# A change to a kernel

A Trainium2 kernel in Tile. Each change is traced through the code before it is run; then its result is given, and at the end why.

## The inputs

From the reference program:

~~~python
kernel_name = 'mk_conv_attn_hybrid_d2_conv_nchw128_9bfef1'
~~~

The reference program's inputs, by name, type and shape:

~~~text
x: float32 [4, 128, 64, 64]
L0_conv_seed_tok_w: float32 [8, 128]
L0_conv_seed_tok_b: float32 [8]
L0_conv_seed_detok_w: float32 [128, 8]
L0_conv_seed_detok_b: float32 [128]
L0_conv_sm_in_w: float32 [66, 8]
L0_conv_sm_in_b: float32 [66]
L0_conv_sm_conv_w: float32 [48, 3]
L0_conv_sm_conv_b: float32 [48]
L0_conv_sm_A_log: float32 [2]
L0_conv_sm_D: float32 [2]
L0_conv_sm_dt_bias: float32 [2]
L0_conv_sm_rms_w: float32 [16]
L0_conv_sm_out_w: float32 [8, 16]
L0_conv_cm_in_w: float32 [2, 196, 16]
L0_conv_cm_in_b: float32 [2, 196]
L0_conv_cm_conv_w: float32 [2, 160, 3]
L0_conv_cm_conv_b: float32 [2, 160]
L0_conv_cm_A_log: float32 [2, 4]
L0_conv_cm_D: float32 [2, 4]
L0_conv_cm_dt_bias: float32 [2, 4]
L0_conv_cm_rms_w: float32 [2, 32]
L0_conv_cm_out_w: float32 [2, 16, 32]
L0_conv_cross_W: float32 [8, 8]
L0_conv_norm1_w: float32 [128]
L0_conv_norm1_b: float32 [128]
L0_conv_norm2_w: float32 [128]
L0_conv_norm2_b: float32 [128]
L0_conv_fc1_w: float32 [256, 128]
L0_conv_fc1_b: float32 [256]
L0_conv_dw_w: float32 [256, 1, 3, 3]
L0_conv_dw_b: float32 [256]
L0_conv_fc2_w: float32 [128, 256]
L0_conv_fc2_b: float32 [128]
L0_conv_skip_scale: float32 [1]
L1_attn_Wq: float32 [128, 128]
L1_attn_bq: float32 [128]
L1_attn_Wk: float32 [128, 128]
L1_attn_bk: float32 [128]
L1_attn_Wv: float32 [128, 128]
L1_attn_bv: float32 [128]
L1_attn_gamma: float32 [128]
L1_attn_beta: float32 [128]
L1_attn_Wo: float32 [128, 128]
L1_attn_bo: float32 [128]
L1_ffn_router_w: float32 [128, 8]
L1_ffn_router_b: float32 [8]
L1_ffn_expert_w: float32 [8, 128, 128]
L1_ffn_expert_b: float32 [8, 128]
~~~

## The kernel

This version passes the check below. Parts that the changes do not touch are left out, as marked.

~~~python
from contextlib import ExitStack
from itertools import islice
import numpy as np
import concourse.bass as bass
import concourse.tile as tile
from concourse import mybir
from concourse.masks import make_identity
F32 = mybir.dt.float32
F32R = mybir.dt.float32r
U32 = mybir.dt.uint32
AF = mybir.ActivationFunctionType
ALU = mybir.AluOpType
AX = mybir.AxisListType
ENG = mybir.EngineType
PSUM = bass.MemoryType.PSUM
NBATCH, C, IMG = 4, 128, 64
L = IMG * IMG
LB = 512
NBLK = L // LB
Q = 64
NT = LB // Q
NU = NT // 2
NHEAD, HD = 4, 32
NEXP = 8
E_BUFS = 4
LNEXP = "natural_log_exp_and_others"
class Spec:
    def __init__(self, nh, n, nl, row0, rows):
        self.nh, self.n, self.nl = nh, n, nl
        self.row0, self.rows = row0, rows
        self.ng = nl // 4
        self.np = nl // 2
        self.di = nh * 8
        self.iB, self.iC, self.ix, self.iz, self.idt = 0, 384, 768, 1344, 1536
        self.nw = 1536 + 128 * self.np
SEED = Spec(nh=2, n=16, nl=4, row0=32, rows=8)
CASC = Spec(nh=4, n=64, nl=8, row0=16, rows=16)
MCOLS = ["bz", "bx", "bB", "bC", "wx0", "wx1", "wx2", "wB0", "wB1", "wB2", "wC0", "wC1",
         "wC2", "cx", "cB", "cC", "D", "rms", "bdt", "dtb", "alog"]
def pack_mamba(s, in_w, in_b, conv_w, conv_b, A_log, D, dt_bias, rms_w, out_w):
    di, n = s.di, s.n
    W = np.zeros((4, 2, 16, s.nw), np.float32)
# ... lines 43 to 47 left out
    def col(at, n):
        return slice(at, at + n)
# ... lines 50 to 67 left out
    W = W.reshape(128, -1)
    def put(name, stride, v):
        for o in range(0, 128, stride):
            cols[o:o + len(v), MCOLS.index(name)] = v
# ... lines 72 to 83 left out
def cat(parts):
    at, where, arrays = 0, {}, []
    for name, a in parts:
        a = np.asarray(a, np.float32).reshape(a.shape[0], -1)
        if a.shape[0] < 128:
            a = np.concatenate([a, np.zeros((128 - a.shape[0], a.shape[1]), np.float32)])
        where[name] = (at, at + a.shape[1])
        arrays.append(a)
        at += a.shape[1]
    return np.ascontiguousarray(np.concatenate(arrays, 1)), where
def constants():
# ... lines 95 to 104 left out
    parts = [
# ... lines 106 to 109 left out
        ("iota", np.tile(np.arange(NEXP), (128, 1))),
        ("reset", np.tile(np.arange(LB) % Q != 0, (128, 1))),
# ... lines 112 to 128 left out
    def lk(name):
        return np.asarray(a["L0_conv_" + name])
    def at(name):
        return np.asarray(a["L1_attn_" + name])
    def fk(name):
        return np.asarray(a["L1_ffn_" + name])
# ... lines 135 to 140 left out
    tok = np.zeros((128, 32), np.float32)
# ... lines 142 to 168 left out
    def __init__(self, t, where):
        self.t, self.where = t, where
    def __call__(self, name, rows=None):
        lo, hi = self.where[name]
        return self.t[:, lo:hi] if rows is None else self.t[rows, lo:hi]
class Shared:
    def __init__(self, nc, const, ident, eps, fix):
        self.nc, self.const, self.ident, self.eps = nc, const, ident, eps
        self.xp = []
        for i in range(4):
            xp = fix.tile([128, 2, 8, 48], F32, name=f"xp{i}")
            nc.gpsimd.memset(xp, 0.0)
            self.xp.append(xp)
        self.turn = 0
    def wide(self, name):
        return self.psd.tile([128, 2, LB], F32, tag="d", name=name)
def run(*gens):
    live = [[g, 0, n] for g, n in gens]
    while live:
        e = min(live, key=lambda e: (e[1] + 1) / e[2])
        try:
            next(e[0])
            e[1] += 1
        except StopIteration:
            live.remove(e)
def taps(x4, p, k):
    return x4[:, p, k:k + LB].rearrange("p (c u l) -> p c u l", c=2, l=Q)
def paired(d):
    return d.rearrange("p (u c l) -> p c u l", c=2, l=Q)
class Mamba:
    def __init__(self, sh, spec, name, w, cols, fix):
        self.sh, self.s, self.name = sh, spec, name
        nc, s = sh.nc, spec
        wc = fix.tile([128, 128 * s.ng + len(MCOLS)], F32, name="wc_" + name)
# ... lines 203 to 205 left out
        self.W = sh.wp.tile([128, 2048], F32R, tag="W", name="W_" + name)
        lo = slice(64, 128)
        for at in range(0, s.nw, LB):
            to = min(at + LB, s.nw)
            raw = sh.work.tile([128, 2, LB], F32, tag="e", bufs=E_BUFS, name="raw")[:, :, 0:to - at]
# ... lines 211 to 213 left out
            W = self.W[:, at:to]
            nc.vector.tensor_copy(W, raw[:, 0, :])
            nc.vector.tensor_sub(W[lo], raw[lo, 0, :], W[lo].bitcast(F32))
        self.bdt = fix.tile([128, 1], F32, name="bdt_" + name)
        nc.vector.tensor_add(self.bdt, self.col("bdt"), self.col("dtb"))
        self.A = fix.tile([128, 1], F32, name="A_" + name)
        nc.scalar.activation(self.A, self.col("alog"), AF.Exp)
        nc.vector.tensor_scalar(self.A, self.A, -1.0, None, ALU.mult)
        self.bias = {}
        for kind in "xBC":
            bs = fix.tile([128, 3], F32, name=f"bias{kind}_{name}")
# ... lines 225 to 229 left out
        self.halo = fix.tile([128, s.np, 2], F32, name="halo_" + name)
    def w(self, at):
        return self.W[:, at:at + 128]
    def col(self, name):
        i = MCOLS.index(name)
        return self.cols[:, i:i + 1]
    def reset(self):
        nc, s = self.sh.nc, self.s
        self.first = True
        nc.gpsimd.memset(self.halo, 0.0)
        self.last = self.sh.work.tile([128, s.np * 32], F32, tag="last_" + self.name, name="last0_" + self.name)
        nc.gpsimd.memset(self.last, 0.0)
    def silu(self, out, d, kind, first):
        nc, bs = self.sh.nc, self.bias[kind]
        nc.scalar.activation(out, d, AF.Silu, bias=bs[:, 2:3])
        if first:
            for i in range(2):
                nc.scalar.activation(out[:, :, i:i + 1], d[:, :, i:i + 1], AF.Silu, bias=bs[:, i:i + 1])
    PREP = 7
    def prep(self, it, hl):
        sh, s, nc = self.sh, self.s, self.sh.nc
        big, work, const = sh.big, sh.work, sh.const
# ... lines 252 to 255 left out
        x4 = big.tile([128, npr, LB + 2], F32R, tag="x4", name="x4")
# ... lines 257 to 273 left out
        u = work.tile([128, LB], F32, tag="u", bufs=1, name="u")
        nc.scalar.activation(u, pd, AF.Abs, bias=self.bdt)
        rl = work.tile([128, LB], F32, tag="rl", bufs=1, name="rl")
        nc.scalar.activation(rl, pd, AF.Relu, bias=self.bdt)
        yield
        nc.scalar.activation(u, u, AF.Exp, scale=-1.0)
        w1 = work.tile([128, LB], F32, tag="w1", bufs=1, name="w1")
        nc.vector.tensor_scalar(w1, u, 1.0, None, ALU.add)
        yield
        sd = work.tile([128, LB], F32, tag="sd", bufs=1, name="sd")
# ... lines 284 to 289 left out
        acs = work.tile([128, LB], F32, tag="acs", bufs=3, name="acs")
# ... lines 291 to 296 left out
        nc.scalar.activation(u, u, AF.Exp, scale=const("s_side"))
        nc.vector.tensor_mul(sd, sd, u)
        cde = work.tile([128, NT + 2], F32, tag="cde", name="cde")
# ... lines 300 to 303 left out
        cdx = work.tile([128, 16, NT + 2], F32, tag="cdx", bufs=1, name="cdx")
# ... lines 305 to 310 left out
        cds = work.tile([128, 16, NT + 2], F32, tag="cds", name="cds")
        nc.vector.tensor_copy(cds[:, 0:n, :].rearrange("p a t -> p (a t)"), pd)
        it["cds"] = cds
        pt = sh.ps("pt_sd").rearrange("s (u r) -> s u r", r=128)
# ... lines 315 to 317 left out
        for U in range(NU // 2):
            sdT = work.tile([128, ng, 8, 8], F32, tag="sdT", bufs=4, name="sdT")
# ... lines 320 to 324 left out
    FRONT = 8
    def front(self, it):
        sh, s, nc = self.sh, self.s, self.sh.nc
        big, work, const = sh.big, sh.work, sh.const
# ... lines 329 to 331 left out
        def rhs(p, k):
            return taps(x4, p, k)
        zs = big.tile([128, NU, ng, 2 * Q], F32, tag="zs", bufs=2, name="zs")
        xs = big.tile([128, NU, ng, 2 * Q], F32, tag="xs", bufs=1, name="xs")
        Bc = big.tile([128, npr, LB], F32, tag="Bc", bufs=1, name="Bc")
        Cc = big.tile([128, npr, LB], F32, tag="Cc", bufs=1, name="Cc")
        def by_tile(t):
            return t.rearrange("p u g x -> p g u x")
# ... lines 340 to 370 left out
        y = big.tile([128, NU, ng, 2 * Q], F32, tag="y", bufs=2, name="y")
        nc.scalar.activation(by_tile(y), d[:, 0:ng, :].rearrange("p g (u x) -> p g u x", u=NU), AF.Exp)
        cd = work.tile([128, 2, 16, 8, NU], F32, tag="cd", bufs=1, name="cd")
# ... lines 374 to 378 left out
        def pair(ap, u):
            return ap[:, 2 * u * Q:2 * (u + 1) * Q]
        gms, bTs, xds, xps = [], [], [], []
        for U in range(NU // 2):
# ... lines 383 to 387 left out
            bT = work.tile([128, 2, npr, 128], F32, tag="bT", name="bT")
# ... lines 389 to 396 left out
            xd = work.tile([128, ng, 8, 32], F32, tag="xd", name="xd")
# ... lines 398 to 420 left out
            gm = work.tile([128, 2, 2, 2, ng * Q], F32, tag="gm", bufs=4, name="gm")
# ... lines 422 to 428 left out
        S = sh.wide("ps_st").rearrange("p c (x u) -> p c x u", u=NU)[:, :, 0:m, :]
# ... lines 430 to 439 left out
        st = work.tile([128, 2, m, NU], F32, tag="st", bufs=1, name="st_" + self.name)
        prev = self.last
        for c in range(2):
            before = prev.rearrange("p (a d) -> p a d", d=8) if c == 0 else (
                st[:, 0, :, NU - 1].rearrange("p (a d) -> p a d", d=8))
            if c == 1 or not first:
                inj = work.tile([128, 16, 8], F32, tag="inj", bufs=1, name="inj")
# ... lines 447 to 452 left out
        self.last = work.tile([128, s.np * 32], F32, tag="last_" + self.name, name="last_" + self.name)
# ... lines 454 to 471 left out
    BACK = 13
    def back(self, it, out):
        sh, s, nc = self.sh, self.s, self.sh.nc
        work, const, ng = sh.work, sh.const, s.ng
# ... lines 476 to 479 left out
        def exponentials(u):
            U, i = divmod(u, 2)
            if i == 0:
                a3 = acs3[:, u:u + 2]
                rt = work.tile([128, 4, 2, 2, Q], F32, tag="rt", bufs=1, name="rt")
# ... lines 485 to 487 left out
                lt = work.tile([128, ng, 2, 2, Q], F32, tag="lt", bufs=1, name="lt")
# ... lines 489 to 502 left out
            for k in range(2):
                e = work.tile([128, 2, 4, ng * Q], F32, tag="e", bufs=E_BUFS, name="e")
                nc.scalar.activation(e.rearrange("s j h x -> s j (h x)"), ds[k][:, :, 0:256 * ng], AF.Exp)
                es[u].append(e)
        def within(u):
            U, i = divmod(u, 2)
            py = sh.psy.tile([128, 2, LB], F32, tag="y", name="py")
# ... lines 510 to 546 left out
        nc.scalar.activation(y, d, AF.Ln, bias=sh.eps, scale=4.0 / s.nh)
        nc.scalar.activation(y, y, AF.Exp, scale=-0.5)
# ... lines 549 to 557 left out
def rsqrt(nc, out, in_, eps):
    nc.scalar.activation(out, in_, AF.Ln, bias=eps)
    nc.scalar.activation(out, out, AF.Exp, scale=-0.5)
def layer_norm(nc, pool, ps, avg, out, x, eps, tag):
    pm = ps("ps_mean")
    nc.tensor.matmul(pm, lhsT=avg, rhs=x, start=True, stop=True)
    nc.vector.tensor_sub(out, x, pm)
    r = pool.tile([128, LB], F32, tag=tag, name="ln_r")
    nc.scalar.activation(r, out, AF.Square)
    pv = ps("ps_var")
    nc.tensor.matmul(pv, lhsT=avg, rhs=r, start=True, stop=True)
    r = pool.tile([128, LB], F32, tag=tag, name="ln_r")
    rsqrt(nc, r, pv, eps)
    nc.vector.tensor_mul(out, out, r)
    return r, pv
def group_norm(nc, const, fix, tmp, ps, x, eps):
    mean = fix.tile([128, NBATCH], F32, name="gn_mean")
    var = fix.tile([128, NBATCH], F32, name="gn_var")
    for b in range(NBATCH):
        xb = tmp.tile([128, L], F32, tag="gnx", name="gnx")
        (nc.sync if b % 2 == 0 else nc.scalar).dma_start(out=xb, in_=x[b])
        st = tmp.tile([128, NBLK, 6], F32, tag="bn", name="bn")
        for k in range(NBLK):
            nc.vector.bn_stats(st[:, k, :], xb[:, k * LB:(k + 1) * LB])
        mv = tmp.tile([128, 2], F32, tag="mv", name="mv")
# ... lines 583 to 587 left out
    shift = fix.tile([128, NBATCH], F32, name="gn_shift")
# ... lines 589 to 594 left out
    scale = fix.tile([128, NBATCH], F32, name="gn_scale")
# ... lines 596 to 598 left out
def blk(k):
    return slice(k * LB, (k + 1) * LB)
def layer0(tc, T, td, const, ident, eps, where, batches):
    nc = tc.nc
    with ExitStack() as ctx:
        fix = ctx.enter_context(tc.tile_pool(name="fix0", bufs=1))
        psw = ctx.enter_context(tc.tile_pool(name="psw", bufs=2, space=PSUM))
        dram = ctx.enter_context(tc.tile_pool(name="dram0", bufs=1, space=bass.MemoryType.DRAM))
        def ps(name):
            return psw.tile([128, LB], F32, tag="w", name=name)
        pbt = fix.tile(list(T["pb"].shape), F32, name="pb")
        nc.gpsimd.dma_start(out=pbt, in_=T["pb"])
        P = Cols(pbt, where["pb"])
        sh = Shared(nc, const, ident, eps, fix)
        with tc.tile_pool(name="gn", bufs=2) as tmp:
            lo, hi = where["const"]["grp"]
            grp = tmp.tile([128, 128], F32, name="grp")
            nc.gpsimd.dma_start(out=grp, in_=T["const"][:, lo:hi])
            scale, shift = group_norm(nc, lambda name: grp, fix, tmp, ps, T["x"], eps)
        h1 = [fix.tile([128, 10, 66], F32, name=f"h1_{i}") for i in range(2)]
        for t in h1:
            nc.gpsimd.memset(t, 0.0)
        wmix = fix.tile([128, 8, 16], F32, name="wmix")
        with tc.tile_pool(name="mixing", bufs=1) as tmp:
            ws = tmp.tile([128, 8], F32, name="ws")
            m = tmp.tile([128, 1], F32, name="ws_m")
            nc.vector.tensor_reduce(m, P("cross"), AX.X, ALU.max, negate=True)
            s = tmp.tile([128, 1], F32, name="ws_s")
# ... lines 627 to 631 left out
        bias2 = fix.tile([128, 1], F32, name="bias2")
        nc.vector.tensor_add(bias2, P("n2b"), P("detok_b"))
        work = ctx.enter_context(tc.tile_pool(name="work", bufs=2))
        big = ctx.enter_context(tc.tile_pool(name="big", bufs=2))
        sh.work, sh.big, sh.ps = work, big, ps
        sh.wp = ctx.enter_context(tc.tile_pool(name="wp", bufs=2))
        sh.psd = ctx.enter_context(tc.tile_pool(name="psd", bufs=2, space=PSUM))
        sh.psy = ctx.enter_context(tc.tile_pool(name="psy", bufs=1, space=PSUM))
        gfd = dram.tile([128, L], F32, name="gfd")
        def load(b, k):
            xin = work.tile([128, LB], F32, tag="xg", bufs=3, name="xin")
            nc.sync.dma_start(out=xin, in_=T["x"][b, :, blk(k)])
            return xin
        def normed(b, k):
            xg = load(b, k)
            nc.vector.tensor_scalar(xg, xg, scale[:, b:b + 1], shift[:, b:b + 1], ALU.mult, ALU.add)
            return xg
        def halves(x):
            hl = dram.tile([2, 128, LB], F32, tag="hl", bufs=8, name="hl")
            hi = work.tile([128, LB], F32R, tag="hi", bufs=1, name="hi")
            nc.scalar.copy(hi, x)
            lo = work.tile([128, LB], F32R, tag="lo", bufs=1, name="lo")
            nc.vector.tensor_sub(lo, x, hi.bitcast(F32))
            for i, t in enumerate((hi, lo)):
                nc.sync.dma_start(out=hl[i], in_=t.bitcast(F32))
            return hl
        mamba = {}
        def branch(name):
            if name not in mamba:
                mamba[name] = Mamba(sh, SEED if name == "seed" else CASC, name, T["w_" + name], T["c_" + name], fix)
            return mamba[name]
        class Seed:
            def __init__(self, k):
                self.k, self.i, self.last = k, None, False
            def prep(self):
# ... lines 667 to 673 left out
                    nc.tensor.matmul(pg[32 * b:32 * b + 32, :], lhsT=P("tok"), rhs=normed(b, k),
                                     start=True, stop=True)
                g = work.tile([128, LB], F32, tag="xg", bufs=3, name="g")
# ... lines 677 to 682 left out
            def done(self, po):
                gf = self.ys
                nc.vector.tensor_add(gf, po, gf)
                nc.sync.dma_start(out=gfd[:, blk(self.k)], in_=gf)
            def front(self):
                return self.m.front(self.it)
            def before(self):
                return gfd[:, blk(self.k)]
            def back(self):
                if self.i != 0:
                    self.ys = work.tile([128, LB], F32, tag="ys", name="ys")
                    nc.sync.dma_start(out=self.ys, in_=self.before())
                return self.m.back(self.it, self.done)
        sums, mids = {}, {}
        class Cascade(Seed):
            def __init__(self, b, i, k):
                self.b, self.i, self.k = b, i, k
                self.last = i == 1 and k == NBLK - 1
            def prep(self):
# ... lines 702 to 706 left out
                if i == 1:
                    if k == 0:
                        sums[b] = work.tile([128, NBLK], F32, tag="sums", name="sums")
# ... lines 710 to 718 left out
                r = work.tile([128, LB], F32, tag="sq", name="ln_r")
# ... lines 720 to 724 left out
                nc.vector.tensor_mul(xn, xn, r)
                nc.vector.tensor_scalar(xn, xn, P("n1w"), P("n1b"), ALU.mult, ALU.add)
                nc.sync.dma_start(out=td[b, :, blk(k)], in_=xn)
                yield
# ... lines 729 to 731 left out
            def before(self):
                return td[self.b, :, blk(self.k)]
            def done(self, po):
                b, k = self.b, self.k
                if self.i == 0:
                    mids[b, k] = halves(po)
                    return
                ys = self.ys
                nc.vector.scalar_tensor_tensor(ys, ys, P("skip"), po, ALU.mult, ALU.add,
                                               accum_out=sums[b][:, k:k + 1])
                nc.sync.dma_start(out=td[b, :, blk(k)], in_=ys)
        def ffn(b):
            outs, accs = {}, {}
            gmix = work.tile([128, 1], F32, tag="gmix", name="gmix")
            tot = work.tile([128, 1], F32, tag="tot", name="tot")
            nc.vector.tensor_reduce(tot, sums.pop(b), AX.X, ALU.add)
            pg = ps("ps_mix")[:, 0:1]
            nc.tensor.matmul(pg, lhsT=wmix.rearrange("p a b -> p (a b)"), rhs=tot, start=True, stop=True)
            nc.vector.tensor_scalar(gmix, pg, 1.0 / L, None, ALU.mult)
            yield
            def merge(k):
                y = work.tile([128, LB], F32, tag="outs", bufs=3, name="outs")
                outs[k] = y
                nc.sync.dma_start(out=y, in_=td[b, :, blk(k)])
                nc.vector.tensor_scalar(y, y, gmix, None, ALU.add)
                pm = ps("ps_mean")
                nc.tensor.matmul(pm, lhsT=const("avg"), rhs=y, start=True, stop=True)
                nc.vector.tensor_sub(y, y, pm)
                yield
                r = work.tile([128, LB], F32, tag="sq", name="ln_r")
# ... lines 762 to 764 left out
                gf = work.tile([128, LB], F32, tag="gf8", bufs=1, name="gf8")[0:8, :]
# ... lines 766 to 769 left out
                pd = ps("ps_det")
                nc.tensor.matmul(pd, lhsT=P("detok", slice(0, 8)), rhs=gf, start=True, stop=True)
                nc.vector.scalar_tensor_tensor(y, y, P("n2w"), pd, ALU.mult, ALU.add)
                xg = normed(b, k)
                nc.vector.scalar_tensor_tensor(y, y, bias2, xg, ALU.add, ALU.add)
                yield
            def conv(k):
                w1 = P("fc1").rearrange("p (g o) -> p g o", g=2)
                accs[k] = []
                for g in range(2):
                    h = h1[g]
                    if k == 0:
                        nc.gpsimd.memset(h[:, 0, :], 0.0)
                    if k == NBLK - 1:
                        nc.gpsimd.memset(h[:, 9, :], 0.0)
                    b1 = P("fc1_b")[:, g:g + 1]
                    ph = ps("ps_h")
                    nc.tensor.matmul(ph, lhsT=w1[:, g, :], rhs=outs[k], start=True, stop=True)
                    nc.vector.tensor_scalar(h[:, 1:9, 1:65], ph.rearrange("p (r w) -> p r w", w=IMG),
                                            b1, None, ALU.add)
                    for row, src, at in ((0, k - 1, LB - IMG), (9, k + 1, 0)):
                        if not 0 <= src < NBLK:
                            continue
                        ph = ps("ps_hh")[:, 0:IMG]
                        nc.tensor.matmul(ph, lhsT=w1[:, g, :], rhs=outs[src][:, at:at + IMG],
                                         start=True, stop=True)
                        nc.vector.tensor_scalar(h[:, row, 1:65], ph, b1, None, ALU.add)
                    acc = work.tile([128, LB], F32, tag="acc", name="acc")
                    a3 = acc.rearrange("p (r w) -> p r w", w=IMG)
                    for i in range(9):
                        tap = h[:, i // 3:i // 3 + 8, i % 3:i % 3 + IMG]
                        w = P("dw")[:, 9 * g + i:9 * g + i + 1]
                        if i == 0:
                            nc.vector.tensor_scalar(a3, tap, w, P("dw_b")[:, g:g + 1], ALU.mult, ALU.add)
                        else:
                            nc.vector.scalar_tensor_tensor(a3, tap, w, a3, ALU.mult, ALU.add)
                        if i == 4:
                            yield
                    accs[k].append(acc)
                    yield
            def close(k):
                acc = accs.pop(k)
                for a in acc:
                    nc.scalar.activation(a, a, AF.Gelu_apprx_tanh)
# ... lines 814 to 819 left out
                t = work.tile([128, LB], F32, tag="ys", name="t")
                nc.vector.scalar_tensor_tensor(t, pf, P("fc2_b"), outs[k], ALU.add, ALU.add)
                nc.gpsimd.tensor_add(t, t, xin)
                nc.sync.dma_start(out=td[b, :, blk(k)], in_=t)
                yield
            for k in range(NBLK + 2):
                if k < NBLK:
                    yield from merge(k)
                if k > 1:
                    yield from close(k - 2)
                if 0 < k <= NBLK:
                    yield from conv(k - 1)
        FFN = 1 + 8 * NBLK
        ctx.enter_context(tc.manual_schedule(engines={ENG.Activation}))
        items = [Seed(k) for k in range(NBLK)]
        every = [(b, k) for b in batches for k in range(NBLK)]
        for n in range(len(every) + 2):
            if n < len(every):
# ... lines 838 to 841 left out
        for s in range(-1, len(items) + 1):
# ... lines 843 to 847 left out
            if s + 1 < len(items):
                gens.append((items[s + 1].prep(), Mamba.PREP + 4))
            if pending is not None:
                gens.append((islice(pending, 5), 5))
# ... lines 852 to 857 left out
def layer1(tc, T, td, const, ident, eps, where, out, batches):
    nc = tc.nc
    NQT = L // 128
    LEAD = 44
    with ExitStack() as ctx:
        fix = ctx.enter_context(tc.tile_pool(name="fix1", bufs=1))
        kvp = ctx.enter_context(tc.tile_pool(name="kv", bufs=3))
        work = ctx.enter_context(tc.tile_pool(name="work1", bufs=2))
        dram = ctx.enter_context(tc.tile_pool(name="dram1", bufs=2, space=bass.MemoryType.DRAM))
        psm = ctx.enter_context(tc.tile_pool(name="psm", bufs=2, space=PSUM))
        pss = ctx.enter_context(tc.tile_pool(name="pss1", bufs=2, space=PSUM))
        psa = ctx.enter_context(tc.tile_pool(name="psa", bufs=1, space=PSUM))
        def ps(name):
            return psm.tile([128, LB], F32, tag="m", name=name)
        pct = fix.tile(list(T["pc"].shape), F32, name="pc")
        nc.scalar.dma_start(out=pct, in_=T["pc"])
        P = Cols(pct, where["pc"])
        eps6 = fix.tile([128, 1], F32, name="eps6")
        nc.gpsimd.memset(eps6, 1e-6)
        ones = fix.tile([128, 32], F32, name="ones")
        nc.gpsimd.memset(ones, 1.0)
        ones2 = fix.tile([128, 128], F32R, name="ones2")
        nc.vector.tensor_copy(ones2, const("two").to_broadcast([128, 128]))
        packs = []
        for i in range(2):
            pk = fix.tile([128, 4, 128], F32, name=f"pack{i}")
            nc.gpsimd.memset(pk, 0.0)
            packs.append(pk)
        nc.scalar.preload_act_table_set(LNEXP)
        ctx.enter_context(tc.manual_schedule(engines={ENG.PE, ENG.DVE, ENG.Pool}))
        qscale = 1.0 / float(np.sqrt(np.float32(HD)))
        qds, kds, vds, cds = {}, {}, {}, {}
        def tmp(tag, name=None, bufs=2, dtype=F32):
            return work.tile([128, LB], dtype, tag=tag, bufs=bufs, name=name or tag)
        def prepare(b, k):
            if k == 0:
                qds[b] = dram.tile([2, 128, L], F32, tag="qd", name="qd")
                kds[b] = dram.tile([2, 128, L], F32, tag="kd", name="kd")
                vds[b] = dram.tile([NHEAD, 128, NQT * HD], F32, tag="vd", name="vd")
            tk = tmp("tk")
            nc.sync.dma_start(out=tk, in_=td[b, :, blk(k)])
            yield 0.7, True
            pm = ps("ps_mean")
            nc.tensor.matmul(pm, lhsT=const("avg"), rhs=tk, start=True, stop=True)
            xl = tmp("xl")
            nc.vector.tensor_sub(xl, tk, pm)
            r = tmp("r")
            nc.scalar.activation(r, xl, AF.Square)
            yield 0.1, True
            pv = ps("ps_var")
            nc.tensor.matmul(pv, lhsT=const("avg"), rhs=r, start=True, stop=True)
            r = tmp("r")
            v = tmp("v")
            nc.scalar.activation(r, pv, AF.Ln, bias=eps)
            nc.scalar.copy(v, pv)
            nc.scalar.activation(r, r, AF.Exp, scale=-0.5)
            yield 0.7, False
            nc.vector.tensor_mul(xl, xl, r)
            f = tmp("f", "rr")
            nc.scalar.activation(f, r, AF.Square)
            yield 0.7, False
            nc.vector.tensor_mul(v, v, f)
            rsqrt(nc, v, v, eps6)
            nc.gpsimd.tensor_add(tk, tk, xl)
            nc.sync.dma_start(out=td[b, :, blk(k)], in_=tk)
            yield 1.3, False
            nc.vector.tensor_mul(v, v, xl)
            nc.vector.tensor_scalar(v, v, P("gamma"), P("beta"), ALU.mult, ALU.add)
            for name, dst in (("q", qds[b]), ("k", kds[b])):
                yield 0.75, True
                pq = ps("ps_" + name)
                nc.tensor.matmul(pq, lhsT=P("w" + name), rhs=v, start=True, stop=True)
                f = tmp("f", name + "f")
                if name == "q":
                    nc.vector.tensor_scalar(f, pq, P("bq"), qscale, ALU.add, ALU.mult)
                else:
                    nc.vector.tensor_scalar(f, pq, P("bk"), None, ALU.add)
                hi = tmp("hi", name + "h", 2, F32R)
                nc.scalar.copy(hi, f)
                yield 0.7, False
                lo = tmp("lo", name + "l", 2, F32R)
                nc.vector.tensor_sub(lo, f, hi.bitcast(F32))
                for i, src in enumerate((hi, lo)):
                    nc.sync.dma_start(out=dst[i, :, blk(k)], in_=src.bitcast(F32))
            yield 0.7, True
# ... lines 943 to 946 left out
            V = work.tile([128, NHEAD, 4, HD], F32, tag="f", name="vf")
            nc.vector.tensor_add(V, pvv.rearrange("p (i h d) -> p h i d", i=4, h=NHEAD),
                                 P("bv").rearrange("p (h d) -> p h d", h=NHEAD)[:, :, None, :].to_broadcast(
                                     [128, NHEAD, 4, HD]))
            for h in range(NHEAD):
                nc.sync.dma_start(out=vds[b][h, :, 128 * k:128 * k + 128], in_=V[:, h].rearrange("p i d -> p (i d)"))
        def tail(b, k):
            pa = work.tile([128, 2, 4, LB], F32, tag="parts", bufs=1, name="parts")
            for h in range(NHEAD):
                nc.sync.dma_start(out=pa[HD * h:HD * h + HD], in_=cds.pop((b, h, k)).rearrange("s i d l -> d s i l"))
            tk = tmp("tt", bufs=2)
            nc.sync.dma_start(out=tk, in_=td[b, :, blk(k)])
            for s in (1, 0):
                yield
                nc.gpsimd.tensor_add(pa[:, s, 0], pa[:, s, 0], pa[:, s, 1])
                yield
                nc.gpsimd.tensor_add(pa[:, s, 2], pa[:, s, 2], pa[:, s, 3])
                yield
                nc.gpsimd.tensor_add(pa[:, s, 0], pa[:, s, 0], pa[:, s, 2])
            cx = tmp("cx", bufs=1)
            for i in range(2):
                yield 1.8, False
                for tok in (slice(256 * i, 256 * i + 128), slice(256 * i + 128, 256 * i + 256)):
                    nc.vector.reciprocal(cx[:, tok], pa[:, 1, 0, tok])
            yield 0.7, False
            nc.vector.tensor_mul(cx, cx, pa[:, 0, 0])
            yield 0.75, True
            po = ps("ps_o")
            nc.tensor.matmul(po, lhsT=P("wo"), rhs=cx, start=True, stop=True)
            nc.vector.scalar_tensor_tensor(tk, po, P("bo"), tk, ALU.add, ALU.add)
            yield 0.7, True
            pm = ps("ps_mean2")
            nc.tensor.matmul(pm, lhsT=const("avg"), rhs=tk, start=True, stop=True)
            xl = tmp("xt", bufs=2)
            nc.vector.tensor_sub(xl, tk, pm)
            r = tmp("r")
            nc.scalar.activation(r, xl, AF.Square)
            yield 0.1, True
            pv = ps("ps_var2")
            nc.tensor.matmul(pv, lhsT=const("avg"), rhs=r, start=True, stop=True)
            r = tmp("r")
            rsqrt(nc, r, pv, eps)
            yield 0.7, False
            nc.vector.tensor_mul(xl, xl, r)
            yield 0.8, True
            pl = ps("ps_l")[:, 0:4 * NEXP]
            for i in range(4):
                nc.tensor.matmul(pl[:, NEXP * i:NEXP * (i + 1)], lhsT=xl[:, 128 * i:128 * i + 128],
                                 rhs=P("rw"), start=True, stop=True)
            lg = work.tile([128, 4, NEXP], F32, tag="lg", name="lg")
            nc.vector.tensor_add(lg, pl.rearrange("p (i e) -> p i e", i=4),
                                 P("rb")[:, None, :].to_broadcast([128, 4, NEXP]))
            top = work.tile([128, 4, 8], F32, tag="top", name="top")
            idx = work.tile([128, 4, 8], U32, tag="idx", name="idx")
            for i in range(4):
                nc.vector.max(top[:, i, :], lg[:, i, :])
            yield 1.2, False
            g = work.tile([128, 4, 2], F32, tag="gate", name="gate")
            nc.vector.tensor_sub(g[:, :, 1:2], top[:, :, 1:2], top[:, :, 0:1])
            nc.scalar.activation(g[:, :, 1:2], g[:, :, 1:2], AF.Exp)
            for i in range(4):
                nc.vector.max_index(idx[:, i, :], top[:, i, :], lg[:, i, :])
            yield 1.4, False
            idf = work.tile([128, 4, 8], F32, tag="idf", name="idf")
            nc.vector.tensor_copy(idf, idx)
            nc.vector.tensor_scalar(g[:, :, 0:1], g[:, :, 1:2], 1.0, None, ALU.add)
            nc.vector.reciprocal(g[:, :, 0:1], g[:, :, 0:1])
            nc.vector.tensor_mul(g[:, :, 1:2], g[:, :, 1:2], g[:, :, 0:1])
            w = work.tile([128, 2, 4, NEXP], F32, tag="w", name="w")
            iota = const("iota")[:, None, :].to_broadcast([128, 4, NEXP])
            def gate(j):
                nc.vector.tensor_tensor(w[:, j], iota, idf[:, :, j:j + 1].to_broadcast([128, 4, NEXP]),
                                        ALU.is_equal)
                nc.vector.tensor_mul(w[:, j], w[:, j], g[:, :, j:j + 1].to_broadcast([128, 4, NEXP]))
            gate(0)
            yield 1.0, False
            gate(1)
            nc.vector.tensor_add(w[:, 0], w[:, 0], w[:, 1])
            yield 0.1, True
            pw = ps("ps_w")
            for i in range(4):
                nc.tensor.transpose(pw[0:NEXP, 128 * i:128 * i + 128], w[:, 0, i, :], ident)
            wT = work.tile([NEXP, LB], F32, tag="wT", bufs=1, name="wT")
            nc.scalar.copy(wT, pw[0:NEXP, :])
            o = tmp("o")
            ew = P("ew").rearrange("p (e c) -> p e c", e=NEXP)
            sums = []
            def close():
                i, acc = sums.pop(0)
                tok = slice(128 * i, 128 * i + 128)
                pf = ps("ps_f")[:, 0:128]
                nc.tensor.matmul(pf, lhsT=P("eb", slice(0, NEXP)), rhs=wT[:, tok], start=True, stop=False)
                nc.tensor.matmul(pf, lhsT=acc, rhs=ident, start=False, stop=True)
                nc.vector.tensor_add(o[:, tok], pf, tk[:, tok])
            for i in range(4):
                tok = slice(128 * i, 128 * i + 128)
                acc = work.tile([128, 128], F32, tag="acc", name="acc")
                for e in range(0, NEXP, 2):
                    yield (1.0 if i and e == 4 else 0.7), True
                    if i and e == 4:
                        close()
                    pe = ps("ps_e")[:, 0:256]
                    nc.tensor.matmul(pe, lhsT=xl[:, tok], rhs=ew[:, e:e + 2, :].rearrange("p e c -> p (e c)"),
                                     start=True, stop=True)
                    for j in range(2):
                        we = w[:, 0, i, e + j:e + j + 1]
                        if e + j == 0:
                            nc.vector.tensor_scalar(acc, pe[:, 0:128], we, None, ALU.mult)
                        else:
                            nc.vector.scalar_tensor_tensor(acc, pe[:, 128 * j:128 * j + 128], we, acc, ALU.mult, ALU.add)
                sums.append((i, acc))
            yield 0.3, True
            close()
            nc.sync.dma_start(out=out[b, :, blk(k)], in_=o)
        units = [(b, h, k) for b in batches for k in range(NBLK) for h in range(NHEAD)]
        k4s, Vs, q4s, mxs, mrows = {}, {}, {}, {}, {}
        def load(u):
            if u >= len(units):
                return
            b, h, k = units[u]
            if h == 0 and k == 0:
                while ahead or todo:
                    if not ahead:
                        ahead.append(start(todo.pop(0)))
                    advance(ahead)
            k4 = kvp.tile([128, L], F32R, tag="k4", name="k4")
# ... lines 1073 to 1075 left out
            q4 = work.tile([128, LB], F32R, tag="q4", bufs=5, name="q4")
# ... lines 1077 to 1079 left out
            V = kvp.tile([128, NQT, HD], F32, tag="V", name="V")
            nc.sync.dma_start(out=V.rearrange("p t d -> p (t d)"), in_=vds[b][h])
            k4s[u], q4s[u], Vs[u] = k4, q4, V
        def maximum(n):
# ... lines 1084 to 1086 left out
            if i == 0:
                if u == 0:
                    load(0)
                mxs[u] = work.tile([128, 4, NBLK], F32, tag="mx", name="mx")
            if i == 16:
                load(u + 1)
            b, h, k = units[u]
            qt, kb = divmod(i, NBLK)
            p = ps("ps_mx")
            nc.tensor.matmul(p, lhsT=q4s[u][:, 128 * qt:128 * qt + 128], rhs=k4s[u][:, blk(kb)],
                             start=True, stop=True)
            nc.vector.tensor_reduce(mxs[u][:, qt, kb:kb + 1], p, AX.X, ALU.max)
        def shift(u):
            yield 0.7, False
            pk = packs[u % 2].rearrange("p q (j c) -> p q j c", c=32)
            nm = work.tile([128, 4], F32, tag="nm", name="nm")
            nc.vector.tensor_reduce(nm, mxs.pop(u), AX.X, ALU.max, negate=True)
            mh = work.tile([128, 4], F32R, tag="mh", name="mh")
            nc.vector.tensor_copy(mh, nm)
            mhf = mh.bitcast(F32)
            nc.scalar.copy(pk[:, :, :, 0], mhf[:, :, None].to_broadcast([128, 4, 4]))
            nc.vector.tensor_sub(pk[:, :, :, 1], nm[:, :, None].to_broadcast([128, 4, 4]),
                                 mhf[:, :, None].to_broadcast([128, 4, 4]))
            yield 0.1, True
            pt = ps("ps_sh")
            for qt in range(4):
                nc.tensor.transpose(pt[:, 128 * qt:128 * qt + 128], packs[u % 2][:, qt, :], ident)
            mr = work.tile([128, LB], F32R, tag="mr", bufs=3, name="mr")
            nc.scalar.copy(mr, pt)
            mrows[u] = mr
        def scores(u, g, n):
            pts = [pss.tile([128, 2, LB], F32, tag="s", name="ps_s") for _ in range(2)]
            for j in range(4):
                rows = slice(32 * j, 32 * j + 32)
                nc.tensor.matmul(pts[j // 2][:, j % 2, :], lhsT=ones2[rows, :], rhs=mrows[u][rows, :],
                                 start=True, stop=False)
            for j in range(4):
                kt = 4 * g + j
                nc.tensor.matmul(pts[j // 2][:, j % 2, :], lhsT=k4s[u][:, 128 * kt:128 * kt + 128],
                                 rhs=q4s[u], start=False, stop=True)
                if j == 1:
                    maximum(n)
            e = work.tile([128, 4, LB], F32, tag="e", bufs=3, name="e")
            for j in range(2):
                nc.scalar.activation(e[:, 2 * j:2 * j + 2], pts[j], AF.Exp)
            s2 = work.tile([128, 2, LB], F32, tag="s2", name="s2")
            nc.gpsimd.tensor_add(s2, e[:, 0:2], e[:, 2:4])
            s = tmp("es", bufs=6)
            nc.gpsimd.tensor_add(s, s2[:, 0], s2[:, 1])
            return e, s
        accs, dens = {}, {}
        def save(u, i, p):
            raw = tmp("raw", bufs=3)
            nc.scalar.copy(raw, p)
            nc.sync.dma_start(out=cds[units[u]][i].rearrange("i d l -> (i d) l"), in_=raw)
        def context(u, g, e):
            if g == 0:
                accs[u] = psa.tile([128, LB], F32, tag="acc", name="acc")
            for j in range(4):
                nc.tensor.matmul(accs[u][32 * j:32 * j + 32, :], lhsT=Vs[u][:, 4 * g + j, :], rhs=e[:, j, :],
                                 start=g == 0, stop=g == 7)
            if g == 7:
                cds[units[u]] = dram.tile([2, 4, HD, LB], F32, tag="cd", bufs=12, name="cd")
                save(u, 0, accs.pop(u))
                q4s.pop(u), mrows.pop(u), k4s.pop(u), Vs.pop(u)
        def total(u, half, sums):
            if half == 0:
                dens[u] = psa.tile([128, LB], F32, tag="den", name="den")
            for j, s in enumerate(sums):
                nc.tensor.matmul(dens[u][32 * j:32 * j + 32, :], lhsT=ones, rhs=s, start=half == 0, stop=half == 1)
            if half == 1:
                save(u, 1, dens.pop(u))
        shifts, ahead, behind, timed, soon = [], [], [], [], []
        steps = [0]
        def start(task):
            return [task, *next(task)]
        def advance(tasks):
            entry = tasks[0]
            try:
                entry[1:] = next(entry[0])
            except StopIteration:
                tasks.pop(0)
        def background(budget, due):
            pe = False
            for tasks in (shifts, ahead, behind) if steps[0] < due - 8 else (shifts, behind, ahead):
                if tasks is ahead and todo and not ahead:
                    ahead.append(start(todo.pop(0)))
                if not tasks or budget <= 0 or (pe and tasks[0][2]) or (tasks is ahead and steps[0] > due + 4):
                    continue
                budget -= tasks[0][1]
                pe = pe or (tasks[0][2] and tasks is not shifts)
                steps[0] += tasks is ahead
                advance(tasks)
            return budget
        PREP = 10 * NBLK
        todo, live = [], []
        for t in range(5 * NBLK + 5):
            if t % 5 == 0 and t < 5 * NBLK:
                live.append(prepare(batches[0], t // 5))
                next(live[-1])
            live = [p for p in live if next(p, None) is not None]
        for n in range(LEAD):
            maximum(n)
            if n == 31:
                for _ in shift(0):
                    pass
        pending, sums, full, budget = None, [], None, 0.0
        per = 8 * NHEAD * NBLK
        for G in range(8 * len(units) + 2):
            u, g = divmod(G, 8)
            n = 4 * G + LEAD
            if u < len(units):
                if G % per == 0 and G // per + 1 < len(batches):
                    steps[0] = 0
                    todo.extend(prepare(batches[G // per + 1], k) for k in range(NBLK))
                maximum(n)
                e, ss = scores(u, g, n + 1)
# ... lines 1204 to 1207 left out
            while soon and soon[0][0] <= G:
                behind.append(start(soon.pop(0)[1]))
            budget = background(min(budget + 1.3, 1.3), PREP * (G % per) / (per - 30))
            if u < len(units):
                maximum(n + 2)
            if pending is not None:
                pu, pg, pe, psum = pending
                context(pu, pg, pe)
                sums.append(psum)
            if full is not None:
                total(*full)
# ... lines 1219 to 1225 left out
            if pending is not None and pg % 4 == 3:
                full, sums = (pu, pg // 4, sums), []
            if u < len(units):
                maximum(n + 3)
                if (n + 4) % 32 == 0 and (n + 3) // 32 < len(units):
                    shifts.append(start(shift((n + 3) // 32)))
                    advance(shifts)
            pending = (u, g, e, ss) if u < len(units) else None
        for _, task in timed:
            next(task)
# ... lines 1236 to 1238 left out
def emit(tc, T, where, out, batches=range(NBATCH), layers=(0, 1), td=None):
    nc = tc.nc
    with ExitStack() as ctx:
        cp = ctx.enter_context(tc.tile_pool(name="const", bufs=1))
        ct = cp.tile(list(T["const"].shape), F32, name="const_sb")
        nc.gpsimd.dma_start(out=ct, in_=T["const"])
        const = Cols(ct, where["const"])
        ident = cp.tile([128, 128], F32, name="ident")
        make_identity(nc, ident)
        eps = cp.tile([128, 1], F32, name="eps")
        nc.gpsimd.memset(eps, 1e-5)
        if td is None:
            dram = ctx.enter_context(tc.tile_pool(name="dram", bufs=1, space=bass.MemoryType.DRAM))
            td = dram.tile([NBATCH, C, L], F32, name="td")
        if 0 in layers:
            layer0(tc, T, td, const, ident, eps, where, batches)
        if 1 in layers:
            layer1(tc, T, td, const, ident, eps, where, out, batches)
def kernel(**inputs):
    import concourse.bacc as bacc
    from concourse.bass_utils import run_bass_kernel_spmd
    nc = bacc.Bacc("TRN2", target_bir_lowering=False, num_devices=1)
    arrays, where = pack_inputs(inputs)
    T = {k: nc.dram_tensor(f"in_{k}", v.shape, F32, kind="ExternalInput").ap() for k, v in arrays.items()}
    out = nc.dram_tensor("out_0", (NBATCH, C, L), F32, kind="ExternalOutput").ap()
    with tile.TileContext(nc) as tc:
        emit(tc, T, where, out)
    r = run_bass_kernel_spmd(nc, [{f"in_{k}": v for k, v in arrays.items()}], core_ids=[0])
    return r.results[0]["out_0"].reshape(NBATCH, C, IMG, IMG)
~~~

## The check

Each version is built for the chip and then run in the instruction-level simulator with its race detector on. The run must end, and the outputs must be finite and agree with the reference within bounds. A version can fail by a data race, a semaphore race, a deadlock, NaN or inf, wrong values, a read of memory that it has not written, or a refusal by the build. The simulator fills memory that was never written with NaN and refuses most reads of bytes that still belong to an earlier tile. Tile gives a tile its slot at its first write; tiles of one tag take their slots in the order in which the code first writes them, while other ready work may be reordered; a deadlock over slots is found when the kernel is built.

## Change 1, to the kernel above

~~~diff
--- before.py
+++ after.py
@@ -864,7 +864,7 @@
         kvp = ctx.enter_context(tc.tile_pool(name="kv", bufs=3))
         work = ctx.enter_context(tc.tile_pool(name="work1", bufs=2))
         dram = ctx.enter_context(tc.tile_pool(name="dram1", bufs=2, space=bass.MemoryType.DRAM))
-        psm = ctx.enter_context(tc.tile_pool(name="psm", bufs=2, space=PSUM))
+        psm = ctx.enter_context(tc.tile_pool(name="psm", bufs=3, space=PSUM))
         pss = ctx.enter_context(tc.tile_pool(name="pss1", bufs=2, space=PSUM))
         psa = ctx.enter_context(tc.tile_pool(name="psa", bufs=1, space=PSUM))
         def ps(name):
@@ -880,8 +880,8 @@
         nc.vector.tensor_copy(ones2, const("two").to_broadcast([128, 128]))
         packs = []
         for i in range(2):
-            pk = fix.tile([128, 4, 128], F32, name=f"pack{i}")
-            nc.gpsimd.memset(pk, 0.0)
+            pk = fix.tile([128, 4, 128], F32R, name=f"pack{i}")
+            nc.gpsimd.memset(pk.bitcast(F32), 0.0)
             packs.append(pk)
         nc.scalar.preload_act_table_set(LNEXP)
         ctx.enter_context(tc.manual_schedule(engines={ENG.PE, ENG.DVE, ENG.Pool}))
@@ -911,18 +911,19 @@
             nc.scalar.activation(r, pv, AF.Ln, bias=eps)
             nc.scalar.copy(v, pv)
             nc.scalar.activation(r, r, AF.Exp, scale=-0.5)
-            yield 0.7, False
-            nc.vector.tensor_mul(xl, xl, r)
+            yield 0.4, False
+            nc.gpsimd.tensor_mul(xl, xl, r)
             f = tmp("f", "rr")
             nc.scalar.activation(f, r, AF.Square)
-            yield 0.7, False
-            nc.vector.tensor_mul(v, v, f)
+            yield 0.4, False
+            nc.gpsimd.tensor_mul(v, v, f)
             rsqrt(nc, v, v, eps6)
+            yield 0.4, False
             nc.gpsimd.tensor_add(tk, tk, xl)
             nc.sync.dma_start(out=td[b, :, blk(k)], in_=tk)
-            yield 1.3, False
-            nc.vector.tensor_mul(v, v, xl)
-            nc.vector.tensor_scalar(v, v, P("gamma"), P("beta"), ALU.mult, ALU.add)
+            yield 0.4, False
+            nc.gpsimd.tensor_mul(v, v, xl)
+            nc.scalar.activation(v, v, AF.Identity, bias=P("beta"), scale=P("gamma"))
             for name, dst in (("q", qds[b]), ("k", kds[b])):
                 yield 0.75, True
                 pq = ps("ps_" + name)
@@ -934,9 +935,9 @@
                     nc.vector.tensor_scalar(f, pq, P("bk"), None, ALU.add)
                 hi = tmp("hi", name + "h", 2, F32R)
                 nc.scalar.copy(hi, f)
-                yield 0.7, False
+                yield 0.4, False
                 lo = tmp("lo", name + "l", 2, F32R)
-                nc.vector.tensor_sub(lo, f, hi.bitcast(F32))
+                nc.gpsimd.tensor_sub(lo, f, hi.bitcast(F32))
                 for i, src in enumerate((hi, lo)):
                     nc.sync.dma_start(out=dst[i, :, blk(k)], in_=src.bitcast(F32))
             yield 0.7, True
@@ -964,12 +965,12 @@
                 yield
                 nc.gpsimd.tensor_add(pa[:, s, 0], pa[:, s, 0], pa[:, s, 2])
             cx = tmp("cx", bufs=1)
-            for i in range(2):
-                yield 1.8, False
-                for tok in (slice(256 * i, 256 * i + 128), slice(256 * i + 128, 256 * i + 256)):
-                    nc.vector.reciprocal(cx[:, tok], pa[:, 1, 0, tok])
-            yield 0.7, False
-            nc.vector.tensor_mul(cx, cx, pa[:, 0, 0])
+            yield 0.0, False
+            nc.scalar.activation(cx, pa[:, 1, 0], AF.Ln)
+            nc.scalar.activation(cx, cx, AF.Exp, scale=-1.0)
+            yield 0.4, False
+            nc.gpsimd.tensor_mul(cx, cx, pa[:, 0, 0])
+            yield 0.0, False
             yield 0.75, True
             po = ps("ps_o")
             nc.tensor.matmul(po, lhsT=P("wo"), rhs=cx, start=True, stop=True)
@@ -986,8 +987,9 @@
             nc.tensor.matmul(pv, lhsT=const("avg"), rhs=r, start=True, stop=True)
             r = tmp("r")
             rsqrt(nc, r, pv, eps)
-            yield 0.7, False
-            nc.vector.tensor_mul(xl, xl, r)
+            yield 0.4, False
+            nc.gpsimd.tensor_mul(xl, xl, r)
+            yield 0.0, False
             yield 0.8, True
             pl = ps("ps_l")[:, 0:4 * NEXP]
             for i in range(4):
@@ -1006,22 +1008,22 @@
             nc.scalar.activation(g[:, :, 1:2], g[:, :, 1:2], AF.Exp)
             for i in range(4):
                 nc.vector.max_index(idx[:, i, :], top[:, i, :], lg[:, i, :])
-            yield 1.4, False
+            yield 0.6, False
             idf = work.tile([128, 4, 8], F32, tag="idf", name="idf")
-            nc.vector.tensor_copy(idf, idx)
+            nc.gpsimd.tensor_copy(idf, idx)
             nc.vector.tensor_scalar(g[:, :, 0:1], g[:, :, 1:2], 1.0, None, ALU.add)
             nc.vector.reciprocal(g[:, :, 0:1], g[:, :, 0:1])
-            nc.vector.tensor_mul(g[:, :, 1:2], g[:, :, 1:2], g[:, :, 0:1])
+            nc.gpsimd.tensor_mul(g[:, :, 1:2], g[:, :, 1:2], g[:, :, 0:1])
             w = work.tile([128, 2, 4, NEXP], F32, tag="w", name="w")
             iota = const("iota")[:, None, :].to_broadcast([128, 4, NEXP])
             def gate(j):
                 nc.vector.tensor_tensor(w[:, j], iota, idf[:, :, j:j + 1].to_broadcast([128, 4, NEXP]),
                                         ALU.is_equal)
-                nc.vector.tensor_mul(w[:, j], w[:, j], g[:, :, j:j + 1].to_broadcast([128, 4, NEXP]))
+                nc.gpsimd.tensor_mul(w[:, j], w[:, j], g[:, :, j:j + 1].to_broadcast([128, 4, NEXP]))
             gate(0)
-            yield 1.0, False
+            yield 0.4, False
             gate(1)
-            nc.vector.tensor_add(w[:, 0], w[:, 0], w[:, 1])
+            nc.gpsimd.tensor_add(w[:, 0], w[:, 0], w[:, 1])
             yield 0.1, True
             pw = ps("ps_w")
             for i in range(4):
@@ -1097,20 +1099,20 @@
                              start=True, stop=True)
             nc.vector.tensor_reduce(mxs[u][:, qt, kb:kb + 1], p, AX.X, ALU.max)
         def shift(u):
-            yield 0.7, False
+            yield 0.5, False
             pk = packs[u % 2].rearrange("p q (j c) -> p q j c", c=32)
+            mx = mxs.pop(u)
             nm = work.tile([128, 4], F32, tag="nm", name="nm")
-            nc.vector.tensor_reduce(nm, mxs.pop(u), AX.X, ALU.max, negate=True)
-            mh = work.tile([128, 4], F32R, tag="mh", name="mh")
-            nc.vector.tensor_copy(mh, nm)
-            mhf = mh.bitcast(F32)
-            nc.scalar.copy(pk[:, :, :, 0], mhf[:, :, None].to_broadcast([128, 4, 4]))
-            nc.vector.tensor_sub(pk[:, :, :, 1], nm[:, :, None].to_broadcast([128, 4, 4]),
-                                 mhf[:, :, None].to_broadcast([128, 4, 4]))
+            nc.vector.tensor_reduce(nm, mx, AX.X, ALU.max, negate=True)
+            nc.vector.tensor_reduce(pk[:, :, :, 0], mx[:, :, None, :].to_broadcast([128, 4, 4, NBLK]), AX.X, ALU.max,
+                                    negate=True)
+            nc.gpsimd.tensor_sub(pk[:, :, :, 1].bitcast(F32), nm[:, :, None].to_broadcast([128, 4, 4]),
+                                 pk[:, :, :, 0].bitcast(F32))
+            yield 0.0, False
             yield 0.1, True
             pt = ps("ps_sh")
             for qt in range(4):
-                nc.tensor.transpose(pt[:, 128 * qt:128 * qt + 128], packs[u % 2][:, qt, :], ident)
+                nc.tensor.transpose(pt[:, 128 * qt:128 * qt + 128], packs[u % 2][:, qt, :].bitcast(F32), ident)
             mr = work.tile([128, LB], F32R, tag="mr", bufs=3, name="mr")
             nc.scalar.copy(mr, pt)
             mrows[u] = mr
@@ -1135,9 +1137,7 @@
             nc.gpsimd.tensor_add(s, s2[:, 0], s2[:, 1])
             return e, s
         accs, dens = {}, {}
-        def save(u, i, p):
-            raw = tmp("raw", bufs=3)
-            nc.scalar.copy(raw, p)
+        def save(u, i, raw):
             nc.sync.dma_start(out=cds[units[u]][i].rearrange("i d l -> (i d) l"), in_=raw)
         def context(u, g, e):
             if g == 0:
@@ -1147,15 +1147,21 @@
                                  start=g == 0, stop=g == 7)
             if g == 7:
                 cds[units[u]] = dram.tile([2, 4, HD, LB], F32, tag="cd", bufs=12, name="cd")
-                save(u, 0, accs.pop(u))
+                raw = tmp("raw")
+                nc.scalar.copy(raw, accs.pop(u))
+                save(u, 0, raw)
                 q4s.pop(u), mrows.pop(u), k4s.pop(u), Vs.pop(u)
         def total(u, half, sums):
+            p = ps("ps_den")
+            for j, s in enumerate(sums):
+                nc.tensor.matmul(p[32 * j:32 * j + 32, :], lhsT=ones, rhs=s, start=True, stop=True)
             if half == 0:
-                dens[u] = psa.tile([128, LB], F32, tag="den", name="den")
-            for j, s in enumerate(sums):
-                nc.tensor.matmul(dens[u][32 * j:32 * j + 32, :], lhsT=ones, rhs=s, start=half == 0, stop=half == 1)
-            if half == 1:
-                save(u, 1, dens.pop(u))
+                dens[u] = tmp("den", bufs=1)
+                nc.scalar.copy(dens[u], p)
+            else:
+                raw = tmp("raw")
+                nc.vector.tensor_add(raw, p, dens.pop(u))
+                save(u, 1, raw)
         shifts, ahead, behind, timed, soon = [], [], [], [], []
         steps = [0]
         def start(task):
@@ -1178,9 +1184,9 @@
                 steps[0] += tasks is ahead
                 advance(tasks)
             return budget
-        PREP = 10 * NBLK
+        PREP = 11 * NBLK
         todo, live = [], []
-        for t in range(5 * NBLK + 5):
+        for t in range(5 * NBLK + 7):
             if t % 5 == 0 and t < 5 * NBLK:
                 live.append(prepare(batches[0], t // 5))
                 next(live[-1])
~~~

### Trace

1. The hunks in diff order.
 - `psm` goes from 2 to 3 PSUM slots.
 - `packs` become F32R, cleared through a bitcast.
 - `prepare` moves products to Pool, uses an `AF.Identity` affine, and gains a yield.
 - `lo` is formed on Pool.
 - `tail`: `cx` becomes Ln then Exp(-1), its product moves to Pool, and the yields change.
 - The `xl` product moves to Pool with one more yield.
 - Gate arithmetic moves partly to Pool.
 - `shift` drops `mh`, writes `pk[..., 0]` by a second `tensor_reduce`, and gains a yield.
 - `save` takes an SBUF tile, and `raw` has 2 slots.
 - `total` uses `ps_den` from `psm` and an SBUF `den` with 1 slot.
 - `PREP` becomes `11 * NBLK`, and the warm-up range is `5 * NBLK + 7`.

2. PSUM banks. `[128, LB]` F32 is 2048 bytes, one bank. The new total is `psm` 3, `pss` 2 tiles of 2 banks = 4, and `psa` only `acc` = 1, since `psa.tile(... tag="den")` is gone. That is 8 of 8, as 2+4+2 was before. SBUF: `raw` loses 2 KiB per partition, `den` gains 2 KiB, and `mh` goes. Space holds.

3. `pk` as F32R. The zeros are written by `nc.gpsimd.memset(pk.bitcast(F32), 0.0)` over the whole tile, so the columns that `shift` never writes are still defined. The reduce input `mx[:, :, None, :].to_broadcast([128, 4, 4, NBLK])` has three free dims 4, 4 (step 0), 8. The output is `[128, 4, 4]` with steps 128 and 32. The shapes agree. Max is a selection, not an accumulated sum, so low-precision addition does not arise. The Pool subtraction reads `nm` and column 0 and writes column 1, all in SBUF. The transpose reads F32 bits against the F32 `ident` and writes F32 PSUM.

4. Could the split of the maximum lose accuracy? Column 0 is meant to be the rounded negative maximum, column 1 the remainder. If the reduce did not round, column 1 would be 0 and `nc.scalar.copy(mr, pt)` would round column 0. The shift would then be slightly off, but the same `e` feeds both `context` and `total`, so the factor divides out. Either reading gives correct attention.

5. Does `mrows[u]` arrive in time with one more yield? `(n + 4) % 32 == 0` with `n = 4G + 44` gives G = 4, 12, and so on. At G=4, `shift(1)` starts, and `advance` runs the reduces to `yield 0.0`. G=5 `background` moves it to `yield 0.1, True`. G=6 emits the transposes and `mr`. `scores(1, 0)` is at G=8. Could the budget skip a call? The last cost subtracted is at most 1.2 from a positive value, so the next `budget + 1.3` is positive, and `shifts` is first in either order with `pe` False. Unit 0 is run out by `for _ in shift(0)`. One trip of slack remains.

6. Warm-up count. The yields in `prepare` are now 0.7, 0.1, 0.4, 0.4, 0.4, 0.4, then two per q and k, then 0.7: 11, so segments 0 to 11. Segments 0 and 1 run at t=5k, segment i at t=5k+i-1. For k=7 the last runs at t=45. The range ends at 46, so the V store of block 7 is emitted. `PREP = 88` matches 11 times 8.

7. Slots across overlapping `prepare` generators.
 - `v`: first write at 5k+1, last use at most in segment 11, at 5k+10. The third `v` is written at 5k+11. Two slots suffice, by one step.
 - `xl`: 5k to 5k+5. Two slots.
 - `tk`: read last by the Pool add and the store in segment 5, t=5k+4.
 - `f`: qf lives 5k+6 to 5k+7, the next block's rr 5k+7 to 5k+8, kf 5k+8 to 5k+9, V at 5k+10. The older generator runs first within one t, so at most two are live.
 - `r`: one live at each yield in `prepare`, one in `tail`, and `ahead` and `behind` each hold one running task.
 
 The middle block k=3 (t=15 to 25) follows the same numbers. Later batches run `ahead` serially. V's own matmuls are left out (lines 943-946), and the edit does not touch them.

8. New operands on Pool: `xl`, `r`, `v`, `f`, `hi`, `lo`, `cx`, `pa`, `idf`, `idx`, `g`, `w`, `nm`, all `work` tiles in SBUF, and `pk`, a `fix` tile in SBUF. `v` was copied out by `nc.scalar.copy(v, pv)`, and `r` is written by ScalarE. None is PSUM, which GPSIMD cannot touch according to the Trainium skill's "PSUM — Partial Sum Buffer". Each Pool operation reads the same partitions that it writes, so each core stays in its own sixteen partitions.

9. `nc.scalar.activation(v, v, AF.Identity, bias=P("beta"), scale=P("gamma"))` computes gamma*v+beta, the same value as the removed multiply and add. "ScalarE: Activation LUTs" gives per-partition scale and bias operands.

10. `cx`. `pa[:, 1, 0]` is the denominator, a sum of exponentials with the row maximum near 1, so at least about 1 and at most about 4096. Ln is finite, and Exp of its negative is the reciprocal to small relative error. `cx` is fully written before the Pool product reads it.

11. `tail` stepping. The seventh `next` still runs the last Pool add and returns a tuple (`yield 0.0, False`), so `start(...)` unpacks two values. The steps after it number 30 against 29 before, counting 16 expert steps. One tail arrives per 32 groups. Can lag block `parts` (1 slot)? Its last read is now in the second step, earlier than before. `behind` goes before `ahead` unless `ahead` is over 8 steps late. By estimate, about 12 `ahead` steps fall in 32 groups; some 10 fit freely beside non-PE steps, leaving one or two blocking trips, about 32 in all. This is tight but bounded. The timing lines 1204-1207 and 1219-1225 are left out and unchanged.

12. `total`. `full` carries four sums for half 0 and four for half 1. Each matmul writes `p[32 * j:32 * j + 32, :]` with `start=True`. The four quadrants differ, so no clear meets another's bits, and all 128 partitions are written. Half 0 copies to `dens[u]`. Half 1 runs `nc.vector.tensor_add(raw, p, dens.pop(u))`, with only one PSUM input. Their sum equals the removed accumulation.

13. Deadlock over `den`, `raw` or `psm`? In code order, `den` of u+1 is first written after the add for u, `raw` alternates context then total, each freed by its own store, and every `ps` tile is consumed before more than three are live. DVE, PE and Pool keep code order, so no reader waits behind its own successor. The `acc` slot is copied out at g=7 before the next g=0.

14. Gate. `w[:, 0]` is compared on DVE, multiplied on Pool, then `gate(1)`, and added on Pool. `g[:, :, 1:2]` is multiplied after the reciprocal on `g[:, :, 0:1]`. The dataflow is unchanged.

15. Weighing. No fault was found. The riskiest new accesses are the F32R reduce into `pk` and the one-slot `den`, closed by steps 3 and 4 and by `dens.pop(u)` preceding the next write. Residual risk lies in a builder rule on the F32R reduce and in tail lag. The forecast is a pass.

Verdict before the run: it passes the check (chance of passing: 85 in 100).

### Result

The version passed the check. It also gave the right result on a Trainium2 chip.

## Why change 1 passed

A near version produced NaN or inf:

~~~text
NonfiniteError: vd_48669 has 16384 nan elements, 12.5%
~~~

From that version to this one:

~~~diff
--- before.py
+++ after.py
@@ -1187,5 +1187,5 @@
         PREP = 11 * NBLK
         todo, live = [], []
-        for t in range(5 * NBLK + 5):
+        for t in range(5 * NBLK + 7):
             if t % 5 == 0 and t < 5 * NBLK:
                 live.append(prepare(batches[0], t // 5))
~~~

The fragile place is the warm-up loop for the first batch. The change adds a yield to `prepare` (`yield 0.4, False` before the Pool add into `tk`), so each generator now has 11 yields and segments 0 to 11. Segments 0 and 1 of block k run at t=5k, and segment i runs at t=5k+i-1. Block 7 starts at t=35, so its segment 11, which stores V into `vds`, runs at t=45. `range(5 * NBLK + 7)` runs t=0 to 46 and reaches it, with one trip to spare.

The near version kept `range(5 * NBLK + 5)`, which ends at t=44. Block 7's generator was dropped after segment 10, so the store to `vds[b][h, :, 128 * k:128 * k + 128]` was never emitted for k=7. Per head, V is 128 by 1024 and the missing part is 128 by 128 = 16384 elements, 12.5%. That matches the message in buffer, count and share. With 10 yields, the earlier kernel finished at t=44, so its bound was sufficient there.

Later batches do not depend on this bound: `load` drains `ahead` and `todo` before a batch's first unit. The deciding rule comes from the code: a Python generator emits its last segment only if it is stepped often enough. The message confirms it.

The trace in hindsight. The forecast was right. Step 6 decided it: 11 yields, last segment of block 7 at t=45, loop ending at 46. The counts in steps 5, 7 and 11 also hold on recount, including 30 tail steps against 29. Step 11 rests partly on left-out scheduling lines and on an estimate, "some 10 fit freely"; step 7 leaves out V's matmuls; step 13 asserts that the `psm` tiles are consumed in time without counting them. The pass settles, for this build, the open doubts about the F32R reduce and about tail lag. Step 15 names the reduce and `den` as riskiest and omits the warm-up bound, though step 6 had closed it.

To carry over. When a yield is added to a generator that a fixed-count loop drives, recount the trip of the last instance's final segment against the loop bound, since an undrained generator silently drops its last stores.
